# Latent attention with RoPE followed by a top-2 mixture of experts

A Trainium2 kernel in Tile, and a series of changes to it. Each change is traced through the code, then its result is given.

The first phase walks 16 groups of 512 tokens: it normalises them, routes each token to two of 16 experts, computes the shared expert, and stores rotated queries, keys and values in SBUF. Causal attention then runs over pairs of query blocks: scores go into E tiles and their maxima into `mx`, Exp pieces queued in `waiting` turn them into weights on ScalarE, and TensorE transposes them for the products with the values. Pairs 0 to 6 run while the routing table is built, an expert loop of 72 steps gathers tokens and applies expert weights, and pairs 7 to 15 run while finished rows are combined and written out. E tiles rotate through the pools `ring_k`, `ra_` and later `rb_`, and PSUM is shared through tags "A", "B", "O" and "T". From `manual_schedule` onwards TensorE, VectorE and ScalarE keep the order of the code, and the slots and tracked accesses of the tiles order the engines against each other.

## The inputs

The reference program's inputs, by name, type and shape:

~~~text
L0_attn_x: float32 [2, 4096, 512]
L0_attn_W_to_kv: float32 [128, 512]
L0_attn_W_compress: float32 [64, 128]
L0_attn_ln_gamma: float32 [64]
L0_attn_ln_beta: float32 [64]
L0_attn_W_q_comp: float32 [64, 64]
L0_attn_W_kv_comp: float32 [128, 64]
L0_attn_W_comp2lat: float32 [128, 64]
L0_attn_W_out_res: float32 [512, 128]
L0_attn_b_out_res: float32 [512]
L0_ffn_router_w: float32 [16, 512]
L0_ffn_gate_w: float32 [16, 512, 256]
L0_ffn_up_w: float32 [16, 512, 256]
L0_ffn_down_w: float32 [16, 256, 512]
L0_ffn_shared_gate_w: float32 [512, 512]
L0_ffn_shared_up_w: float32 [512, 512]
L0_ffn_shared_down_w: float32 [512, 512]
~~~

## The kernel

This version passes the check below.

~~~python
from contextlib import ExitStack
import concourse.bass as bass
import concourse.tile as tile
from concourse import mybir
from concourse.masks import make_identity
from concourse._compat import with_exitstack
F32 = mybir.dt.float32
I32 = mybir.dt.int32
U32 = mybir.dt.uint32
AF = mybir.ActivationFunctionType
ALU = mybir.AluOpType
AX = mybir.AxisListType
DRAM = bass.MemoryType.DRAM
PSUM = bass.MemoryType.PSUM
SP = mybir.EngineType.SP
ORDERED = {mybir.EngineType.PE, mybir.EngineType.DVE, mybir.EngineType.Activation}
P = 128
NB, T, D = 2, 4096, 512
NTOK = NB * T
NT = NTOK // P
NG = NTOK // 512
GPB = T // 512
NPR = T // 256
NPA = 7
DC = 64
NE, FE, FS = 16, 256, 512
TOPK = 2
EPS = 1e-5
NEG = -1e30
SCALE = 1.0 / 8.0
SB = 256
NPF = -(-(NTOK * TOPK - NE * (SB - 1)) // SB)
NBLK = (NTOK * TOPK + NE * (P - 1)) // P
NSG = NBLK - 2 * NPF
NU = NPF + NSG
NSLOT = NBLK * P
WBUFS = 3
GBUFS = 6
@with_exitstack
def tile_mla_then_moe(
    ctx: ExitStack,
    tc: tile.TileContext,
    x: bass.AP,
    W_to_kv: bass.AP,
    W_compress: bass.AP,
    ln_gamma: bass.AP,
    ln_beta: bass.AP,
    W_q_comp: bass.AP,
    W_kv_comp: bass.AP,
    W_comp2lat: bass.AP,
    W_out_res: bass.AP,
    b_out_res: bass.AP,
    router_w: bass.AP,
    gate_w: bass.AP,
    up_w: bass.AP,
    down_w: bass.AP,
    shared_gate_w: bass.AP,
    shared_up_w: bass.AP,
    shared_down_w: bass.AP,
    rope: bass.AP,
    out: bass.AP,
):
    nc = tc.nc
    mm, tr = nc.tensor.matmul, nc.tensor.transpose
    V, S, G = nc.vector, nc.scalar, nc.gpsimd
    dram = ctx.enter_context(tc.tile_pool(name="dram", bufs=1, space=DRAM))
    xn_d = dram.tile([NTOK, D + TOPK], F32, name="xn_d")
    acc_d = dram.tile([NTOK, D], F32, name="acc_d")
    y_d = dram.tile([NSLOT, D], F32, name="y_d")
    ps = ctx.enter_context(tc.tile_pool(name="ps", bufs=2, space=PSUM))
    def psA(name):
        return ps.tile([P, 2, 512], F32, tag="A", name=name)
    def psB(name):
        return ps.tile([P, 512], F32, tag="B", name=name)
    def psO(name, second=False):
        return ps.tile([P, 512], F32, tag="T" if second else "O", name=name, bufs=1)
    keep = ctx.enter_context(tc.tile_pool(name="keep", bufs=1))
    def kept(shape, dtype, name):
        return keep.tile(shape, dtype, tag=name, name=name)
    ident = kept([P, P], F32, "ident")
    make_identity(nc, ident)
    eps_t = kept([P, 1], F32, "eps_t")
    G.memset(eps_t, EPS)
    mask = kept([P, 512], F32, "mask")
    G.memset(mask, 0.0)
    G.affine_select(out=mask[:, 384:512], in_=mask[:, 384:512], compare_op=ALU.is_ge, fill=NEG,
                    base=0, pattern=[[-1, P]], channel_multiplier=1)
    qT = [kept([P, 512], F32, f"qT{h}") for h in range(GPB)]
    kT = [kept([P, 512], F32, f"kT{h}") for h in range(GPB)]
    vv = [kept([P, NB, 4, DC], F32, f"vv{h}") for h in range(GPB)]
    WO = kept([P, D], F32, "WO")
    rl = kept([P, NB, 2 * NPR], F32, "rl")
    pos_all = kept([P, TOPK, NT], U32, "pos_all")
    pos = [pos_all[:, k] for k in range(TOPK)]
    table = kept([P, NBLK], U32, "table")
    choice = kept([P, NBLK], F32, "choice")
    eb = kept([1, NU], I32, "eb")
    iot = kept([P, NBLK], F32, "iot")
    G.iota(iot, pattern=[[1, NBLK]], base=0, channel_multiplier=0, allow_small_or_imprecise_dtypes=True)
    at = ctx.enter_context(tc.tile_pool(name="at", bufs=2))
    tb = ctx.enter_context(tc.tile_pool(name="rt", bufs=1))
    ones = tb.tile([P, P], F32, name="ones")
    G.memset(ones, 1.0)
    tri = tb.tile([P, P], F32, name="tri")
    G.memset(tri, 1.0)
    G.affine_select(out=tri, in_=tri, compare_op=ALU.is_gt, fill=0.0, base=0,
                    pattern=[[1, P]], channel_multiplier=-1)
    oh = [tb.tile([P, NT, NE], F32, name=f"oh{k}") for k in range(TOPK)]
    ranks = tb.tile([P, TOPK, NT], F32, name="ranks")
    rank = [ranks[:, k] for k in range(TOPK)]
    run = tb.tile([P, NE], F32, name="run0")
    G.memset(run, 0.0)
    with tc.tile_pool(name="p1w", bufs=1) as pw:
        gam = pw.tile([P, 1], F32, name="gam")
        bet = pw.tile([P, 1], F32, name="bet")
        RC = pw.tile([P, 4, NE + DC], F32, name="RC")
        Wqk = pw.tile([P, P], F32, name="Wqk")
        Wqk_r = pw.tile([P, P], F32, name="Wqk_r")
        WvT = pw.tile([P, DC], F32, name="WvT")
        b_bc = pw.tile([P, D], F32, name="b_bc")
        Wg = pw.tile([P, 4, FS], F32, name="Wg")
        Wu = pw.tile([P, 4, FS], F32, name="Wu")
        Wd = pw.tile([P, 4, D], F32, name="Wd")
        with tc.tile_pool(name="pro", bufs=1) as pro:
            rw = pro.tile([NE, D], F32, name="rw")
            S.dma_start(out=rw, in_=router_w)
            wtk = pro.tile([P, D], F32, name="wtk")
            S.dma_start(out=wtk, in_=W_to_kv)
            wcm = pro.tile([DC, P], F32, name="wcm")
            S.dma_start(out=wcm, in_=W_compress)
            wqk = pro.tile([P, 2, DC], F32, name="wqk")
            wv = pro.tile([DC, 2, DC], F32, name="wv")
            wcl = pro.tile([P, 2, DC], F32, name="wcl")
            for u in range(2):
                S.dma_start(out=wqk[0:DC, u, :], in_=W_q_comp)
                S.dma_start(out=wqk[DC:P, u, :], in_=W_kv_comp[0:DC, :])
                S.dma_start(out=wv[:, u, :], in_=W_kv_comp[DC:P, :])
                S.dma_start(out=wcl[:, u, :], in_=W_comp2lat)
                S.dma_start(out=gam[u * DC:(u + 1) * DC, :], in_=ln_gamma.unsqueeze(1))
                S.dma_start(out=bet[u * DC:(u + 1) * DC, :], in_=ln_beta.unsqueeze(1))
            wor = pro.tile([P, 4, P], F32, name="wor")
            S.dma_start(out=wor, in_=W_out_res.rearrange("(c p) l -> p c l", p=P))
            G.dma_start(out=Wg, in_=shared_gate_w.rearrange("(c p) f -> p c f", p=P))
            G.dma_start(out=Wu, in_=shared_up_w.rearrange("(c p) f -> p c f", p=P))
            G.dma_start(out=Wd, in_=shared_down_w.rearrange("(c p) f -> p c f", p=P))
            S.dma_start(out=b_bc, in_=b_out_res.partition_broadcast(P))
            pt = psB("pt_rw")
            for c in range(4):
                tr(pt[:, c * NE:(c + 1) * NE], rw[:, c * P:(c + 1) * P], ident[:NE, :NE])
            V.tensor_copy(RC[:, :, 0:NE], pt[:, 0:4 * NE].rearrange("p (c e) -> p c e", e=NE))
            pt = psB("pt_wcm")
            tr(pt[:, 0:DC], wcm, ident[:DC, :DC])
            wcmT = pro.tile([P, DC], F32, name="wcmT")
            V.tensor_copy(wcmT, pt[:, 0:DC])
            pt = psB("pt_wc")
            for c in range(4):
                mm(out=pt[:, c * DC:(c + 1) * DC], lhsT=wtk[:, c * P:(c + 1) * P], rhs=wcmT,
                   start=True, stop=True)
            V.tensor_copy(RC[:, :, NE:], pt[:, 0:4 * DC].rearrange("p (c e) -> p c e", e=DC))
            pt = psB("pt_qk")
            tr(pt[:, 0:P], wqk.rearrange("p u d -> p (u d)"), ident)
            tr(pt[:, P:P + DC], wv.rearrange("p u d -> p (u d)"), ident[:DC, :DC])
            V.tensor_copy(Wqk, pt[:, 0:P])
            V.tensor_copy(WvT, pt[:, P:P + DC])
            for h in (0, DC):
                V.tensor_scalar(Wqk_r[:, h:h + 32], Wqk[:, h + 32:h + 64], -1.0, None, ALU.mult)
                V.tensor_copy(Wqk_r[:, h + 32:h + 64], Wqk[:, h:h + 32])
            pt = psB("pt_wor")
            for c in range(4):
                tr(pt[:, c * P:(c + 1) * P], wor[:, c, :], ident)
            wsum = pro.tile([P, D], F32, name="wsum")
            V.tensor_tensor(wsum, pt, wtk, ALU.add)
            pt = psB("pt_wo")
            mm(out=pt, lhsT=wcl.rearrange("p u d -> p (u d)"), rhs=wsum, start=True, stop=True)
            V.tensor_copy(WO, pt)
        with tc.tile_pool(name="p1", bufs=2) as p1:
            def load_x(g):
                t = p1.tile([P, 4, D], F32, tag="x", name=f"x{g}")
                nc.sync.dma_start(
                    out=t, in_=x[g * 512:(g + 1) * 512, :].rearrange("(i p) d -> p i d", p=P)
                )
                return t
            def rstd_of(mv, n, name):
                r = p1.tile([P, n], F32, tag="rstd", name=name, bufs=4)
                S.activation(r, mv[:, :, 1], AF.Sqrt, bias=eps_t)
                V.reciprocal(r, r)
                return r
            def front(g, xt):
                st = p1.tile([P, 4, 6], F32, tag="st", name=f"st{g}")
                mv = p1.tile([P, 4, 2], F32, tag="mv", name=f"mv{g}")
                for i in range(4):
                    V.bn_stats(st[:, i, :], xt[:, i, :])
                    V.bn_aggr(mv[:, i, :], st[:, i, :])
                r = rstd_of(mv, 4, f"rx{g}")
                xn = p1.tile([P, 4, D + TOPK], F32, tag="xn", name=f"xn{g}")
                for i in range(4):
                    V.tensor_scalar(xn[:, i, 0:D], xt[:, i, :], mv[:, i, 0:1], r[:, i:i + 1],
                                    ALU.subtract, ALU.mult)
                G.tensor_tensor(xt, xt, b_bc.unsqueeze(1).to_broadcast([P, 4, D]), ALU.add)
                return (xn,)
            def rank_of(g, idx8):
                nonlocal run
                j = slice(g * 4, g * 4 + 4)
                idf = p1.tile([P, 4, TOPK], F32, tag="idf", name=f"idf{g}")
                V.tensor_copy(idf, idx8[:, :, 0:TOPK])
                for k in range(TOPK):
                    V.tensor_tensor(oh[k][:, j, :], iot[:, 0:NE].unsqueeze(1).to_broadcast([P, 4, NE]),
                                    idf[:, :, k:k + 1].to_broadcast([P, 4, NE]), ALU.is_equal)
                both = p1.tile([P, 4, NE], F32, tag="both", name=f"both{g}")
                G.tensor_tensor(both, oh[0][:, j, :], oh[1][:, j, :], ALU.add)
                pt = psB(f"prk{g}")
                for u, W in enumerate((tri, ones)):
                    mm(out=pt[:, u * 64:(u + 1) * 64], lhsT=W, rhs=both.rearrange("p i e -> p (i e)"),
                       start=True, stop=True)
                sl = p1.tile([P, 4, NE], F32, tag="sl", name=f"sl{g}")
                for i in range(4):
                    V.tensor_tensor(sl[:, i, :], pt[:, i * NE:(i + 1) * NE], run, ALU.add)
                    nxt = tb.tile([P, NE], F32, tag="run", name=f"run{g}_{i}", bufs=3)
                    V.tensor_tensor(nxt, pt[:, 64 + i * NE:64 + (i + 1) * NE], run, ALU.add)
                    run = nxt
                for k in range(TOPK):
                    t = p1.tile([P, 4, NE], F32, tag="rkt", name=f"rkt{g}_{k}")
                    G.tensor_tensor(t, oh[k][:, j, :], sl, ALU.mult)
                    V.tensor_reduce(rank[k][:, j], t, AX.X, ALU.add)
            def group(g, xt, xn, cn, ahead):
                xnT = p1.tile([P, 4, 512], F32, tag="xnT", name=f"xnT{g}", bufs=1)
                for c in range(4):
                    pt = psB(f"pt{g}_{c}")
                    for i in range(4):
                        tr(pt[:, i * P:(i + 1) * P], xn[:, i, c * P:(c + 1) * P], ident)
                    (S.copy if c % 2 else V.tensor_copy)(xnT[:, c, :], pt)
                plc = psO(f"plc{g}")
                lc = plc.rearrange("p (i f) -> p i f", f=P)
                for i in range(4):
                    for c in range(4):
                        mm(out=lc[:, i, 0:NE + DC], lhsT=xnT[:, c, i * P:(i + 1) * P], rhs=RC[:, c, :],
                           start=(c == 0), stop=(c == 3))
                lg = p1.tile([P, 4, NE], F32, tag="lg", name=f"lg{g}")
                V.tensor_copy(lg, lc[:, :, 0:NE])
                st = p1.tile([P, 4, 6], F32, tag="st", name=f"stc{g}")
                mv = p1.tile([P, 4, 2], F32, tag="mv", name=f"mvc{g}")
                for i in range(4):
                    V.bn_stats(st[:, i, :], lc[:, i, NE:NE + DC])
                    V.bn_aggr(mv[:, i, :], st[:, i, :])
                r = rstd_of(mv, 4, f"rc{g}")
                b = g // GPB
                for i in range(4):
                    V.tensor_scalar(cn[:, i, b, :], lc[:, i, NE:NE + DC], mv[:, i, 0:1], r[:, i:i + 1],
                                    ALU.subtract, ALU.mult)
                top8 = p1.tile([P, 4, 8], F32, tag="top8", name=f"top8{g}")
                idx8 = p1.tile([P, 4, 8], U32, tag="idx8", name=f"idx8{g}")
                for i in range(4):
                    V.max(out=top8[:, i, :], in_=lg[:, i, :])
                    V.max_index(out=idx8[:, i, :], in_max=top8[:, i, :], in_values=lg[:, i, :])
                dl = p1.tile([P, 4, 1], F32, tag="dl", name=f"dl{g}")
                V.tensor_tensor(dl, top8[:, :, 1:2], top8[:, :, 0:1], ALU.subtract)
                S.activation(dl, dl, AF.Exp)
                ww = p1.tile([P, 4, 1], F32, tag="ww", name=f"ww{g}")
                V.tensor_scalar(ww, dl, 1.0, None, ALU.add)
                V.reciprocal(ww, ww)
                V.tensor_copy(xn[:, :, D:D + 1], ww)
                V.tensor_tensor(xn[:, :, D + 1:D + 2], dl, ww, ALU.mult)
                nxt = ahead()
                nc.sync.dma_start(
                    out=xn_d[g * 512:(g + 1) * 512, :].rearrange("(i p) d -> p i d", p=P), in_=xn
                )
                hT = p1.tile([P, 4, 512], F32, tag="hT", name=f"hT{g}", bufs=1)
                for f in range(4):
                    gu = psA(f"gu{g}_{f}")
                    for u, W in enumerate((Wg, Wu)):
                        for c in range(4):
                            mm(out=gu[:, u, :], lhsT=W[:, c, f * P:(f + 1) * P], rhs=xnT[:, c, :],
                               start=(c == 0), stop=(c == 3))
                    sg = p1.tile([P, 512], F32, tag="sg", name=f"sg{g}_{f}")
                    S.activation(sg, gu[:, 0, :], AF.Silu)
                    V.tensor_tensor(hT[:, f, :], sg, gu[:, 1, :], ALU.mult)
                rank_of(g, idx8)
                ac = p1.tile([P, 4, D], F32, tag="ac", name=f"ac{g}", bufs=1)
                for i in range(4):
                    pd = psO(f"pd{g}_{i}", second=(i % 2 == 0))
                    for f in range(4):
                        mm(out=pd, lhsT=hT[:, f, i * P:(i + 1) * P], rhs=Wd[:, f, :],
                           start=(f == 0), stop=(f == 3))
                    V.tensor_tensor(ac[:, i, :], pd, xt[:, i, :], ALU.add)
                nc.sync.dma_start(
                    out=acc_d[g * 512:(g + 1) * 512, :].rearrange("(i p) d -> p i d", p=P), in_=ac
                )
                return nxt
            def project(h, cn):
                cs = p1.tile([P, 2, 512], F32, tag="cs", name=f"cs{h}")
                nc.sync.dma_start(out=cs, in_=rope[:, :, h * 512:(h + 1) * 512])
                pt = psB(f"ptc{h}")
                for i in range(4):
                    tr(pt[:, i * P:(i + 1) * P], cn[:, i].rearrange("p b d -> p (b d)"), ident)
                chT = p1.tile([P, 512], F32, tag="chT", name=f"chT{h}")
                V.tensor_scalar(chT, pt, gam, bet, ALU.mult, ALU.add)
                for w, dst in ((0, qT[h]), (DC, kT[h])):
                    qk = psA(f"qk{h}_{w}")
                    for u, W in enumerate((Wqk, Wqk_r)):
                        for b in range(NB):
                            e = slice(b * DC, (b + 1) * DC)
                            mm(out=qk[e, u, :], lhsT=W[e, w:w + DC], rhs=chT[e, :], start=True, stop=True)
                    ro = p1.tile([P, 2, 512], F32, tag="ro", name=f"ro{h}_{w}")
                    V.tensor_tensor(ro, qk, cs, ALU.mult)
                    G.tensor_tensor(dst, ro[:, 0, :], ro[:, 1, :], ALU.add)
                pv = psA(f"pv{h}")
                for i in range(4):
                    for b in range(NB):
                        e = slice(b * DC, (b + 1) * DC)
                        mm(out=pv[:, b, i * DC:(i + 1) * DC], lhsT=chT[e, i * P:(i + 1) * P],
                           rhs=WvT[e, :], start=True, stop=True)
                S.copy(vv[h].rearrange("p b i d -> p b (i d)"), pv[:, :, 0:4 * DC])
            seq = [b * GPB + h for h in range(GPB) for b in range(NB)]
            x_first = load_x(seq[0])
            cur = (x_first, *front(seq[0], x_first))
            cn = None
            for n, g in enumerate(seq):
                def ahead(n=n):
                    if n + 1 == len(seq):
                        return None
                    t = load_x(seq[n + 1])
                    return (t, *front(seq[n + 1], t))
                if g < GPB:
                    cn = p1.tile([P, 4, NB, DC], F32, tag="cn", name=f"cn{g}")
                cur = group(g, *cur, cn, ahead)
                if g >= GPB:
                    project(g - GPB, cn)
    waiting = []
    def exps(n, upto=None):
        while waiting and (n > 0 or (upto is not None and any(k <= upto for k, _ in waiting))):
            waiting.pop(0)[1]()
            n -= 1
    def bank_pair(name):
        t = psA(name)
        return t[:, 0, :], t[:, 1, :]
    def score_steps(E_tile, p, banks=bank_pair):
        rows = ([], [])
        steps = []
        for i in range(2):
            qb = 2 * p + i
            n = (qb + 1) * P
            nch = (n + 511) // 512
            mx = at.tile([P, NB, 8], F32, tag="mx", name=f"mx{qb}", bufs=4)
            sm = at.tile([P, NB, 4], F32, tag="sm", name=f"sm{qb}", bufs=4)
            nb = at.tile([P, NB], F32, tag="nb", name=f"nb{qb}", bufs=4)
            def chunk(c, i=i, qb=qb, n=n, nch=nch, mx=mx, sm=sm, nb=nb):
                w = min(512, n - c * 512)
                if c % 2 == 0:
                    rows[i].append(E_tile(p, f"E{qb}_{c}"))
                E = rows[i][c // 2]
                sc = banks(f"s{qb}_{c}")
                q = qT[p // 2][:, (qb % 4) * P:(qb % 4 + 1) * P]
                for b in range(NB):
                    e = slice(b * DC, (b + 1) * DC)
                    mm(out=sc[b][:, 0:w], lhsT=q[e, :], rhs=kT[c][e, 0:w], start=True, stop=True)
                o = (c % 2) * 512
                for b in range(NB):
                    dst, m = E[:, b, o:o + w], mx[:, b, c:c + 1]
                    if c == nch - 1:
                        V.tensor_tensor_reduce(out=dst, in0=sc[b][:, 0:w], in1=mask[:, 512 - w:], scale=SCALE,
                                               scalar=NEG, op0=ALU.add, op1=ALU.max, accum_out=m)
                    else:
                        V.tensor_scalar(dst, sc[b][:, 0:w], SCALE, None, ALU.mult, ALU.max, accum_out=m)
                if c < nch - 1:
                    return
                V.tensor_reduce(nb, mx[:, :, 0:nch], AX.X, ALU.max, negate=True)
                def piece(c, b, last):
                    w = min(1024, n - c * 1024)
                    E = rows[i][c][:, b, 0:w]
                    S.activation(E, E, AF.Exp, bias=nb[:, b:b + 1], accum_out=sm[:, b, c:c + 1])
                    if last:
                        r = rl[:, :, qb]
                        V.tensor_reduce(r, sm[:, :, 0:len(rows[i])], AX.X, ALU.add)
                        V.reciprocal(r, r)
                for c in range(len(rows[i])):
                    for b in range(NB):
                        last = c == len(rows[i]) - 1 and b == NB - 1
                        waiting.append(((p, c), lambda c=c, b=b, last=last: piece(c, b, last)))
            for c in range(nch):
                steps.append(lambda c=c, chunk=chunk: chunk(c))
        return rows, steps
    def attention(E_tile, first, last, rows, extras, alternate, E_read=lambda t: None):
        late = []
        def products(p, oT, eTs, n):
            for j, (eT, q0) in eTs:
                for b in range(NB):
                    mm(out=oT[b * DC:(b + 1) * DC, q0:256], lhsT=vv[j // 4][:, b, j % 4, :],
                       rhs=eT[:, b, q0:], start=(j == 0), stop=(j == n - 1))
            if eTs[-1][0] == n - 1:
                V.tensor_copy(qT[p // 2][:, (p % 2) * 256:(p % 2 + 1) * 256], oT[:, 0:256])
        for p in range(first, last):
            nxt, steps = score_steps(E_tile, p + 1) if p + 1 < last else (None, [])
            oT = psO(f"oT{p}", alternate and p % 2 == 1)
            more = extras(p)
            n, M = 2 * p + 2, p + 1
            early = max(1, M - 2)
            for m in range(M):
                exps(0, (p, (2 * m + 1) // 8))
                eTs = []
                for u in range(2):
                    j = 2 * m + u
                    i0 = 1 if j == n - 1 else 0
                    pt = psB(f"et{p}_{j}")
                    for b in range(NB):
                        for i in range(i0, 2):
                            tr(pt[:, b * 256 + i * P:b * 256 + (i + 1) * P],
                               rows[i][j // 8][:, b, (j % 8) * P:(j % 8 + 1) * P], ident)
                    if j % 8 == 7 or j == n - 1:
                        for i in range(2):
                            E_read(rows[i][j // 8])
                    eT = at.tile([P, NB, 256], F32, tag="eT", name=f"eT{p}_{j}", bufs=5)
                    (V.tensor_copy if u == 1 and alternate and m % 3 == 0 else S.copy)(
                        eT[:, :, i0 * P:], pt.rearrange("p (b q) -> p b q", b=NB)[:, :, i0 * P:])
                    eTs.append((j, (eT, i0 * P)))
                for f in more[len(more) * m // M:len(more) * (m + 1) // M]:
                    f()
                if m < early:
                    for f in steps[len(steps) * m // early:len(steps) * (m + 1) // early]:
                        f()
                exps(2)
                if late:
                    late.pop()()
                late.append(lambda p=p, oT=oT, eTs=eTs, n=n: products(p, oT, eTs, n))
            rows = nxt
        late.pop()()
    ring_k = ctx.enter_context(tc.tile_pool(name="rk", bufs=4))
    on_way = tc.tile_pool(name="wx", bufs=1)
    wx = on_way.__enter__()
    ring_a = tc.tile_pool(name="ra", bufs=4)
    ra_ = ring_a.__enter__()
    def E_of(pool, name):
        return pool.tile([P, NB, 1024], F32, tag="E", name=name)
    def E_first(p, name):
        return E_of(ring_k if p % 2 else ra_, name)
    assert NPA % 2 == 1
    in_order = tc.manual_schedule(engines=ORDERED)
    in_order.__enter__()
    rows, todo = score_steps(E_first, 0)
    for f in todo:
        f()
    exps(9)
    tok = tb.tile([P, TOPK, NT], F32, name="tok")
    pid = tb.tile([P, 1], F32, name="pid")
    G.iota(pid, pattern=[[1, 1]], base=0, channel_multiplier=1, allow_small_or_imprecise_dtypes=True)
    G.iota(tok, pattern=[[1, TOPK], [TOPK * P, NT]], base=0, channel_multiplier=TOPK, allow_small_or_imprecise_dtypes=True)
    ft2 = tb.tile([P, 1], F32, name="ft2")
    code = tb.tile([P, NE], F32, name="code")
    sums = [tb.tile([P, 2, NE], F32, name=f"sums{u}") for u in range(2)]
    codes = tb.tile([P, TOPK, NT], F32, name="codes")
    lo = tb.tile([P, TOPK, NT], F32, name="lo")
    hi = tb.tile([P, TOPK, NT], F32, name="hi")
    def offsets():
        cnt_i = tb.tile([P, NE], I32, name="cnt_i")
        V.tensor_copy(cnt_i, run)
        V.tensor_scalar(cnt_i, cnt_i, SB.bit_length() - 1, None, ALU.logical_shift_right)
        fr = tb.tile([P, 2, NE], F32, name="fr")
        V.tensor_copy(fr[:, 0, :], cnt_i)
        rem = tb.tile([P, NE], F32, name="rem")
        V.scalar_tensor_tensor(rem, fr[:, 0, :], -float(SB), run, ALU.mult, ALU.add)
        V.tensor_scalar(cnt_i, rem, float(P - 1), None, ALU.add)
        V.tensor_scalar(cnt_i, cnt_i, P.bit_length() - 1, None, ALU.logical_shift_right)
        V.tensor_copy(fr[:, 1, :], cnt_i)
        ca, cb = sums
        V.tensor_copy(ca, fr)
        s = 1
        while s < NE:
            V.tensor_copy(cb[:, :, 0:s], ca[:, :, 0:s])
            V.tensor_tensor(cb[:, :, s:], ca[:, :, s:], ca[:, :, 0:NE - s], ALU.add)
            ca, cb = cb, ca
            s *= 2
        V.tensor_scalar(ft2, ca[:, 0, NE - 1:NE], 2.0, None, ALU.mult)
        exc = tb.tile([P, 2, NE], F32, name="exc")
        V.tensor_tensor(exc, ca, fr, ALU.subtract)
        V.scalar_tensor_tensor(code, fr[:, 0, :], 128.0, exc[:, 0, :], ALU.mult, ALU.add)
        off = tb.tile([P, NE], F32, name="off")
        V.scalar_tensor_tensor(off, fr[:, 0, :], -2.0, exc[:, 1, :], ALU.mult, ALU.add)
        V.tensor_scalar(off, off, ft2, None, ALU.add)
        V.scalar_tensor_tensor(code, code, 256.0, off, ALU.mult, ALU.add)
        sums[:] = [ca, cb]
    def offsets_of_tokens():
        for k in range(TOPK):
            (V if k == 0 else G).tensor_tensor(oh[k], oh[k], code.unsqueeze(1).to_broadcast([P, NT, NE]), ALU.mult)
        for k in range(TOPK):
            V.tensor_reduce(codes[:, k, :], oh[k], AX.X, ALU.add)
    def slots():
        ci = tb.tile([P, TOPK, NT], U32, name="ci")
        V.tensor_copy(ci, codes)
        part = tb.tile([P, TOPK, NT], U32, name="part")
        field = []
        for shift, bits in ((15, 7), (8, 7), (0, 8)):
            V.tensor_scalar(part, ci, shift, (1 << bits) - 1, ALU.logical_shift_right, ALU.bitwise_and)
            f_k = tb.tile([P, TOPK, NT], F32, name=f"field{shift}")
            V.tensor_copy(f_k, part)
            field.append(f_k)
        fF, fA, fB = field
        V.scalar_tensor_tensor(fF, fF, float(SB), ranks, ALU.mult, ALU.is_le)
        V.scalar_tensor_tensor(fB, fA, -2.0, fB, ALU.mult, ALU.add)
        V.tensor_tensor(fB, fB, fF, ALU.mult)
        V.scalar_tensor_tensor(fA, fA, float(SB), ranks, ALU.mult, ALU.add)
        V.scalar_tensor_tensor(fA, fB, float(P), fA, ALU.mult, ALU.add)
        V.tensor_copy(pos_all, fA)
        V.tensor_scalar(part, pos_all, P - 1, None, ALU.bitwise_and)
        V.tensor_copy(lo, part)
        V.tensor_scalar(part, pos_all, 7, None, ALU.logical_shift_right)
        V.tensor_copy(hi, part)
    ptab = psO("ptab", second=True)
    def fill_table(n):
        j, k = n // TOPK * 4, n % TOPK
        ol = ra_.tile([P, 4, P], F32, tag="ol", name=f"ol{n}", bufs=3)
        V.tensor_tensor(ol, iot[:, 0:P].unsqueeze(1).to_broadcast([P, 4, P]),
                        lo[:, k, j:j + 4].unsqueeze(2).to_broadcast([P, 4, P]), ALU.is_equal)
        oht = ra_.tile([P, 4, NBLK], F32, tag="oht", name=f"oht{n}", bufs=3)
        V.tensor_tensor(oht, iot.unsqueeze(1).to_broadcast([P, 4, NBLK]),
                        hi[:, k, j:j + 4].unsqueeze(2).to_broadcast([P, 4, NBLK]), ALU.is_equal)
        G.tensor_tensor(oht, oht, tok[:, k, j:j + 4].unsqueeze(2).to_broadcast([P, 4, NBLK]), ALU.mult)
        tabled.append((ol, oht))
    tabled = []
    fills = NT // 4 * TOPK
    def add_table(n):
        ol, oht = tabled[n]
        for i in range(4):
            mm(out=ptab[:, 0:NBLK], lhsT=ol[:, i, :], rhs=oht[:, i, :], start=(n == 0 and i == 0),
               stop=(n == fills - 1 and i == 3))
    def experts_of_units():
        fb = tb.tile([P, 1], F32, name="fb")
        V.tensor_scalar(fb, pid, float(NPF), None, ALU.add)
        V.scalar_tensor_tensor(fb, pid, 2.0, fb, ALU.mult, ALU.min)
        ends = tb.tile([P, 2 * NE], F32, name="ends")
        V.tensor_scalar(ends[:, 0:NE], sums[0][:, 0, :], 2.0, None, ALU.mult)
        V.tensor_scalar(ends[:, NE:], sums[0][:, 1, :], ft2, None, ALU.add)
        V.tensor_scalar(ends, ends, fb, None, ALU.is_le)
        eu = tb.tile([P, 1], F32, name="eu")
        V.tensor_reduce(eu, ends, AX.X, ALU.add)
        over = tb.tile([P, 1], F32, name="over")
        V.tensor_tensor(over, fb, ft2, ALU.is_ge)
        V.scalar_tensor_tensor(eu, over, -float(NE), eu, ALU.mult, ALU.add)
        V.tensor_scalar(eu, eu, float(NE - 1), None, ALU.min)
        pt = psB("pt_eu")
        tr(pt[0:1, 0:P], eu, ident)
        V.tensor_copy(eb, pt[0:1, 0:NU])
    units = []
    for n in range(NPF):
        units.append((n, [2 * n, 2 * n + 1]))
        if n < NSG:
            units.append((NPF + n, [2 * NPF + n]))
    flow = [(u, blk) for u, blks in units for blk in blks]
    steps2 = [flow[n:n + 2] for n in range(0, len(flow), 2)]
    weights = {}
    gathered = {}
    def fetch(u):
        e = nc.values_load(
            eb[0:1, u:u + 1], engines=[SP], min_val=0, max_val=NE - 1,
            skip_runtime_bounds_check_because="a count of at most 16 flags, held to 15 on the chip",
        )
        k = len(weights) % (WBUFS + 1)
        pool, bufs = (wx, WBUFS) if k < WBUFS else (ex, 1)
        wgu = pool.tile([P, 4, 2 * FE], F32, tag="wgu", name=f"wgu{u}", bufs=bufs)
        wdn = pool.tile([P, 2, D], F32, tag="wdn", name=f"wdn{u}", bufs=bufs)
        nc.sync.dma_start(
            out=wgu[:, :, 0:FE],
            in_=gate_w[bass.ds(e, 1), :, :].rearrange("e (c p) f -> p (e c) f", p=P))
        nc.sync.dma_start(
            out=wgu[:, :, FE:],
            in_=up_w[bass.ds(e, 1), :, :].rearrange("e (c p) f -> p (e c) f", p=P))
        nc.sync.dma_start(
            out=wdn,
            in_=down_w[bass.ds(e, 1), :, :].rearrange("e (c p) f -> p (e c) f", p=P))
        weights[u] = wgu, wdn
    def fetch_for(t, upto=NU):
        todo = steps2[t] if upto == NU else units[:upto]
        for u, _ in todo:
            if u not in weights:
                fetch(u)
    def gather_for(t):
        for _, n in steps2[t] if t < len(steps2) else []:
            x_n = wx.tile([P, D + TOPK], F32, tag="xg", name=f"xg{n}", bufs=GBUFS)
            G.indirect_dma_start(
                out=x_n, out_offset=None, in_=xn_d,
                in_offset=bass.IndirectOffsetOnAxis(ap=table[:, n:n + 1], axis=0))
            gathered[n] = x_n
    def table_done():
        both = tb.tile([P, NBLK], U32, name="both")
        V.tensor_copy(both, ptab[:, 0:NBLK])
        V.tensor_scalar(table, both, 1, None, ALU.logical_shift_right)
        V.tensor_scalar(both, both, 1, None, ALU.bitwise_and)
        V.tensor_copy(choice, both)
    filling = [offsets, experts_of_units, lambda: fetch_for(0, WBUFS), offsets_of_tokens, slots]
    filling += [lambda: fill_table(0), lambda: fill_table(1)]
    for n in range(fills):
        if n + 2 < fills:
            filling.append(lambda n=n: fill_table(n + 2))
        filling.append(lambda n=n: add_table(n))
    filling += [table_done, lambda: [gather_for(t) for t in range(GBUFS // 2)]]
    macros = NPA * (NPA + 1) // 2 - NPA
    def fill(p):
        k = len(filling)
        done = p * (p + 1) // 2
        return filling[k * done // macros:k * (done + p + 1) // macros]
    attention(E_first, 0, NPA, rows, fill, False)
    ring_a.__exit__(None, None, None)
    with tc.tile_pool(name="ex", bufs=2) as ex:
        fetch_for(1)
        xts = {}
        acts = {}
        slot_w = {}
        def x_T(t):
            xt = ex.tile([P, 2, 4, P], F32, tag="xt", name=f"xt{t}")
            for v, (_, n) in enumerate(steps2[t]):
                x_n = gathered.pop(n)
                pt = psB(f"pxt{n}")
                for c in range(4):
                    tr(pt[:, c * P:(c + 1) * P], x_n[:, c * P:(c + 1) * P], ident)
                V.tensor_copy(xt[:, v].rearrange("p c t -> p (c t)"), pt)
                w = ex.tile([P, 1], F32, tag="sw", name=f"sw{n}", bufs=10)
                V.tensor_tensor(w, x_n[:, D + 1:D + 2], x_n[:, D:D + 1], ALU.subtract)
                V.scalar_tensor_tensor(w, w, choice[:, n:n + 1], x_n[:, D:D + 1], ALU.mult, ALU.add)
                slot_w[n] = w
            xts[t] = xt
        def gate_up(t):
            xt = xts.pop(t)
            pg = psA(f"pg{t}")
            h = ex.tile([P, 2, FE], F32, tag="h", name=f"eh{t}")
            for v, (u, n) in enumerate(steps2[t]):
                for c in range(4):
                    mm(out=pg[:, v, :], lhsT=xt[:, v, c, :], rhs=weights[u][0][:, c, :],
                       start=(c == 0), stop=(c == 3))
            for v, (_, n) in enumerate(steps2[t]):
                sg = ex.tile([P, FE], F32, tag="sg", name=f"esg{n}")
                S.activation(sg, pg[:, v, 0:FE], AF.Silu)
                V.tensor_tensor(h[:, v, :], sg, pg[:, v, FE:], ALU.mult)
            acts[t] = h
        def h_T(t):
            h = acts[t]
            w = len(steps2[t])
            pt = psO(f"pht{t}", second=(t % 2 == 1))
            for v in range(w):
                for c in range(2):
                    k = v * 2 + c
                    tr(pt[:, k * P:(k + 1) * P], h[:, v, c * P:(c + 1) * P], ident)
            hT = ex.tile([P, 4, P], F32, tag="ehT", name=f"ehT{t}")
            V.tensor_copy(hT[:, 0:2 * w].rearrange("p c t -> p (c t)"), pt[:, 0:w * FE])
            acts[t] = hT
        def down(t):
            hT = acts.pop(t)
            py = psA(f"py{t}")
            for v, (u, n) in enumerate(steps2[t]):
                for c in range(2):
                    mm(out=py[:, v, :], lhsT=hT[:, v * 2 + c, :], rhs=weights[u][1][:, c, :],
                       start=(c == 0), stop=(c == 1))
            for v, (_, n) in enumerate(steps2[t]):
                y = ex.tile([P, D], F32, tag="y", name=f"y{n}", bufs=4)
                S.activation(y, py[:, v, :], AF.Copy, scale=slot_w.pop(n))
                S.dma_start(out=y_d[n * P:(n + 1) * P, :], in_=y)
        rows, todo = score_steps(E_first, NPA, lambda name: [psB(f"{name}_{b}") for b in range(NB)])
        half = len(todo) // 2
        t0 = len(steps2) - 2 - len(todo)
        for t in range(2):
            x_T(t)
        for t in range(len(steps2) + 1):
            if t < len(steps2):
                fetch_for(min(t + 2, len(steps2) - 1))
                if t:
                    gather_for(t - 1 + GBUFS // 2)
                gate_up(t)
            if t0 <= t < t0 + len(todo):
                todo[t - t0]()
            if t:
                down(t - 1)
            if t == t0 + half or t == t0 + len(todo):
                exps(99)
            if t + 2 < len(steps2):
                x_T(t + 2)
            if t < len(steps2):
                h_T(t)
    on_way.__exit__(None, None, None)
    rb_ = ctx.enter_context(tc.tile_pool(name="rb", bufs=8))
    fin = ctx.enter_context(tc.tile_pool(name="fin", bufs=2))
    live = []
    def E_rest(p, name):
        pool = rb_ if sum(t[0] is rb_ for t in live) < 8 else ring_k
        t = E_of(pool, name)
        live.append((pool, t))
        return t
    def E_read(t):
        live[:] = [e for e in live if e[1] is not t]
    parts = {}
    def load_parts(p):
        if p >= NPR:
            return
        tiles = {}
        for i in range(2):
            for b in range(NB):
                j = b * (NT // NB) + 2 * p + i
                t = fin.tile([P, D], F32, tag="ac", name=f"fac{j}", bufs=12)
                nc.sync.dma_start(out=t, in_=acc_d[j * P:(j + 1) * P, :])
                tiles[i, b] = j, t
        for k in range(TOPK):
            for j, t in tiles.values():
                G.indirect_dma_start(
                    out=t, out_offset=None, in_=y_d,
                    in_offset=bass.IndirectOffsetOnAxis(ap=pos[k][:, j:j + 1], axis=0),
                    compute_op=ALU.add)
        parts[p] = tiles
    def combine(p, i):
        if i == 0:
            load_parts(p + 2)
        qb = 2 * p + i
        po = psA(f"po{qb}")
        for b in range(NB):
            e = slice(b * DC, (b + 1) * DC)
            mm(out=po[:, b, :], lhsT=qT[p // 2][e, (qb % 4) * P:(qb % 4 + 1) * P], rhs=WO[e, :],
               start=True, stop=True)
        for b in range(NB):
            j, a = parts[p][i, b]
            V.scalar_tensor_tensor(a, po[:, b, :], rl[:, b, qb:qb + 1], a, ALU.mult, ALU.add)
            nc.sync.dma_start(out=out[j * P:(j + 1) * P, :], in_=a)
    done = list(range(NPA))
    def sums_of(p):
        steps = [lambda: None] * 6 if p == NPA else []
        for _ in range(1 if p == NPA else 2):
            if done:
                c = done.pop(0)
                steps += [lambda c=c, i=i: combine(c, i) for i in range(2)]
        done.append(p)
        return steps
    live += [(ring_k, t) for r in rows for t in r]
    for p in range(2):
        load_parts(p)
    attention(E_rest, NPA, NPR, rows, sums_of, True, E_read)
    for c in done:
        for i in range(2):
            combine(c, i)
    in_order.__exit__(None, None, None)
_INS = [
    'L0_attn_x', 'L0_attn_W_to_kv', 'L0_attn_W_compress', 'L0_attn_ln_gamma', 'L0_attn_ln_beta',
    'L0_attn_W_q_comp', 'L0_attn_W_kv_comp', 'L0_attn_W_comp2lat', 'L0_attn_W_out_res',
    'L0_attn_b_out_res', 'L0_ffn_router_w', 'L0_ffn_gate_w', 'L0_ffn_up_w', 'L0_ffn_down_w',
    'L0_ffn_shared_gate_w', 'L0_ffn_shared_up_w', 'L0_ffn_shared_down_w',
]
def _rope():
    import numpy as np
    inv = (np.float32(1.0) / np.float32(10000.0) ** (np.arange(0, DC, 2, dtype=np.float32) / np.float32(DC))).astype(np.float32)
    f = np.arange(T, dtype=np.float32)[None, :] * inv[:, None]
    c, s = np.cos(f), np.sin(f)
    return np.ascontiguousarray(np.stack([np.tile(c, (4, 1)), np.tile(s, (4, 1))], axis=1).astype(np.float32))
def kernel(**inputs):
    import numpy as np
    import concourse.bacc as bacc
    from concourse.bass_utils import run_bass_kernel_spmd as run
    nc = bacc.Bacc("TRN2", target_bir_lowering=False, num_devices=1)
    given = {name: np.ascontiguousarray(inputs[name]) for name in _INS}
    shape = given['L0_attn_x'].shape
    given['L0_attn_x'] = given['L0_attn_x'].reshape(NTOK, D)
    given['rope'] = _rope()
    arrays, args = {}, []
    for name, a in given.items():
        arrays[f"in_{name}_dram"] = a
        args.append(nc.dram_tensor(f"in_{name}_dram", a.shape, mybir.dt.from_np(a.dtype), kind="ExternalInput").ap())
    args.append(nc.dram_tensor("out_0_dram", (NTOK, D), F32, kind="ExternalOutput").ap())
    with tile.TileContext(nc) as tc:
        tile_mla_then_moe(tc, *args)
    r = run(nc, [arrays], core_ids=[0])
    return r.results[0]["out_0_dram"].reshape(shape)
~~~

## The check

Each version is built for the chip and then run in the instruction-level simulator with its race detector on. The run must end, and the outputs must be finite and agree with the reference within bounds. A version can fail by a data race (a PSUM bank conflict among them), a semaphore race, a deadlock, NaN or inf, wrong values, a read of memory that it has not written, or a refusal by the build. The simulator fills memory that was never written with NaN and refuses most reads of bytes that still belong to an earlier tile. Tile gives a tile its slot at its first write; tiles of one tag take their slots in the order in which the code first writes them, while other ready work may be reordered; a deadlock over slots is found when the kernel is built.

## Change 1, to the kernel above

~~~diff
--- before.py
+++ after.py
@@ -666,8 +666,8 @@
                 todo[t - t0]()
             if t:
                 down(t - 1)
-            if t == t0 + half or t == t0 + len(todo):
-                exps(99)
+            if t >= t0 + half:
+                exps(1)
             if t + 2 < len(steps2):
                 x_T(t + 2)
             if t < len(steps2):
@@ -701,6 +701,14 @@
                     in_offset=bass.IndirectOffsetOnAxis(ap=pos[k][:, j:j + 1], axis=0),
                     compute_op=ALU.add)
         parts[p] = tiles
+    turns = [0]
+    def bank_of_three(name):
+        got = []
+        for b in range(NB):
+            k = turns[0] % 3
+            got.append(psO(f"{name}_{b}", True) if k == 2 else psB(f"{name}_{b}"))
+            turns[0] += 1
+        return got
     def combine(p, i):
         if i == 0:
             load_parts(p + 2)
~~~

The change replaces the two `exps(99)` drains in the expert loop with `exps(1)` on every step from `t0 + half` onwards, and defines a helper `bank_of_three`. Two things are to be checked: whether every Exp piece in `waiting` is issued before `attention` transposes the E tile it writes, and whether the PSUM tags "B" and "T" keep their order of tiles with `bank_of_three` defined.

`steps2` has 72 entries (143 blocks, two per step) and `todo` has 8 chunks, so `t0` is 62 and `t0 + half` is 66. The chunk at t = 65 queues four pieces for query block 14, and the chunk at t = 69 queues four for block 15. `exps(1)` runs at t = 66 to 72, seven pops from the front, and leaves one piece with key (7, 1). In `attention`, m = 0 of pair 7 transposes only tiles of index 0, whose four pieces have been issued. The `exps(2)` that ends m = 0 issues the last piece, and its tile is first transposed at j = 8, m = 4. Every piece precedes its transposes.

`turns = [0]` builds a Python list, and `def bank_of_three(name):` only binds a name; the `psO` and `psB` inside it run on a call. `attention` calls `score_steps(E_tile, p + 1)`, which takes `banks=bank_pair` on tag "A", and the expert loop passes its own lambda over `psB`. No line calls the helper, so tags "B" and "T" receive the same tiles in the same order.

Verdict: it passes the check.

Result: the version passed the check.

## Change 2, to the kernel above

~~~diff
--- before.py
+++ after.py
@@ -379,7 +379,7 @@
             for c in range(nch):
                 steps.append(lambda c=c, chunk=chunk: chunk(c))
         return rows, steps
-    def attention(E_tile, first, last, rows, extras, alternate, E_read=lambda t: None):
+    def attention(E_tile, first, last, rows, extras, alternate):
         late = []
         def products(p, oT, eTs, n):
             for j, (eT, q0) in eTs:
@@ -405,9 +405,6 @@
                         for i in range(i0, 2):
                             tr(pt[:, b * 256 + i * P:b * 256 + (i + 1) * P],
                                rows[i][j // 8][:, b, (j % 8) * P:(j % 8 + 1) * P], ident)
-                    if j % 8 == 7 or j == n - 1:
-                        for i in range(2):
-                            E_read(rows[i][j // 8])
                     eT = at.tile([P, NB, 256], F32, tag="eT", name=f"eT{p}_{j}", bufs=5)
                     (V.tensor_copy if u == 1 and alternate and m % 3 == 0 else S.copy)(
                         eT[:, :, i0 * P:], pt.rearrange("p (b q) -> p b q", b=NB)[:, :, i0 * P:])
@@ -675,14 +672,10 @@
     on_way.__exit__(None, None, None)
     rb_ = ctx.enter_context(tc.tile_pool(name="rb", bufs=8))
     fin = ctx.enter_context(tc.tile_pool(name="fin", bufs=2))
-    live = []
+    given = []
     def E_rest(p, name):
-        pool = rb_ if sum(t[0] is rb_ for t in live) < 8 else ring_k
-        t = E_of(pool, name)
-        live.append((pool, t))
-        return t
-    def E_read(t):
-        live[:] = [e for e in live if e[1] is not t]
+        given.append(name)
+        return E_of(rb_ if (len(given) - 1) % 12 < 8 else ring_k, name)
     parts = {}
     def load_parts(p):
         if p >= NPR:
@@ -723,10 +716,9 @@
                 steps += [lambda c=c, i=i: combine(c, i) for i in range(2)]
         done.append(p)
         return steps
-    live += [(ring_k, t) for r in rows for t in r]
     for p in range(2):
         load_parts(p)
-    attention(E_rest, NPA, NPR, rows, sums_of, True, E_read)
+    attention(E_rest, NPA, NPR, rows, sums_of, True)
     for c in done:
         for i in range(2):
             combine(c, i)
~~~

The change drops the `live` list and `E_read`, and lets `E_rest` choose between `rb_` and `ring_k` by a fixed count of eight and four in every twelve tiles. Two things are to be checked: whether the four `ring_k` tiles of pair `NPA` are free when `E_rest` first returns to `ring_k`, and whether each later E tile's first write follows the transposes that free its slot.

Pair 8 asks for six tiles, all in `rb_`. `E_rest` first returns to `ring_k` for block 18's third tile, during pair 8 of `attention`. Pair 7's transposes precede it in TensorE's order, so those four slots come free.

Pairs 8 to 11 ask for six tiles each, later pairs for eight. Counted from 0, block 26 gets requests 32–35 and block 29 gets 44–47, all in `ring_k`. Pair 14's 16 chunks are spread over `early` = 12 trips of pair 13. Block 29's first two tiles take the slots of block 26's first two, transposed by m = 7. Its third tile is chunk 12, at m = 9, while block 26's third tile is read until j = 23, at m = 11.

VectorE, in order, stops at that `V.tensor_scalar`, with the scores in one "A" slot. At m = 10 TensorE runs `combine(12, 0)`, whose `po` takes the second "A" slot, and then chunk 13 needs a third. Both slots are read by VectorE at or behind its stopped instruction. TensorE never reaches m = 11, so the E slot is never released: deadlock.

Verdict: it deadlocks.

Result: the version deadlocked.

~~~text
DeadlockException: Deadlock detected!
Tile fac30_13062 (needed by I-13063, InstDMACopy from kernel.py::688) is waiting for a slot of tag 'ac' of pool 'fin' (bufs=12); all of that tag's slots are held by fac24_12277, fac25_12281, fac26_12505, fac27_12509, fac28_12738, fac29_12742, fac56_12279, fac57_12283, fac58_12507, fac59_12511, fac60_12740, fac61_12744.
Tile E29_4_12714 (needed by I-12718, InstTensorScalarPtr from kernel.py::363) is waiting for a slot of tag 'E' of pool 'rk' (bufs=4); all of that tag's slots are held by E26_4_12112, E26_6_12159, E29_0_12630, E29_2_12681.
Tile s29_5_12777 (needed by I-12778, InstMatmult from kernel.py::355) is waiting for a slot of tag 'A' of pool 'ps' (bufs=2); all of that tag's slots are held by po24_12770, s29_4_12715.
[cut]
~~~

## Change 3, to the kernel above

~~~diff
--- before.py
+++ after.py
@@ -431,11 +431,11 @@
     def E_of(pool, name):
         return pool.tile([P, NB, 1024], F32, tag="E", name=name)
     def E_first(p, name):
-        return E_of(ring_k if p % 2 else ra_, name)
+        return E_of(ring_k if p % 2 or p == 0 else ra_, name)
     assert NPA % 2 == 1
     in_order = tc.manual_schedule(engines=ORDERED)
     in_order.__enter__()
-    rows, todo = score_steps(E_first, 0)
+    rows, todo = score_steps(E_first, 0, bank_pair)
     for f in todo:
         f()
     exps(9)
~~~

The change places the score rows of pair 0 in `ring_k` instead of `ra_`, and passes `bank_pair` explicitly to the first `score_steps`. Two things are to be checked: whether the four slots of `ring_k` hold the E tiles of pairs 0 and 1 together, and whether the first writes into `ring_k`, now for pair 0, wait for earlier tiles in those bytes to be released.

Pair 0 covers query blocks 0 and 1 with one 512-column chunk each, so it takes two E tiles; pair 1, blocks 2 and 3, takes two more. `ring_k` has `bufs=4`, so all four are live together without a wait. Pair 3's two tiles are first written during pair 2 of `attention`, after pair 0's transposes in TensorE's order. Pair 5's four follow the transposes of pairs 1 and 3, and pair 7's four follow those of pair 5. `ra_` then serves pairs 2, 4 and 6 with two, four and four tiles.

`ring_k` is opened after the pools "pro", "p1" and "p1w" have closed, so its bytes can be theirs. The first write is pair 0's `V.tensor_tensor_reduce`. A tile gives up its bytes only after all its accessors, and every accessor of those pools is traced before `score_steps(E_first, 0, bank_pair)`. None of them needs a tile of `ring_k`, so the wait is kept and ends. `bank_pair` is already the default of `banks`, so the PSUM tiles are unchanged.

Verdict: it passes the check.

Result: the version passed the check.

## Change 4, to the kernel above

~~~diff
--- before.py
+++ after.py
@@ -653,7 +653,7 @@
                 S.dma_start(out=y_d[n * P:(n + 1) * P, :], in_=y)
         rows, todo = score_steps(E_first, NPA, lambda name: [psB(f"{name}_{b}") for b in range(NB)])
         half = len(todo) // 2
-        t0 = len(steps2) - 2 - len(todo)
+        t0 = len(steps2) - 6 - len(todo)
         for t in range(2):
             x_T(t)
         for t in range(len(steps2) + 1):
~~~

The change starts the score steps of pair `NPA` four expert steps earlier by lowering `t0`. Two things are to be checked: whether all of `todo` and both `exps(99)` calls fall inside the loop, each drain after the chunks its pieces read, and whether the two tag "B" banks taken by each chunk are evacuated before `x_T` or the next chunk needs them.

`len(steps2)` is 72 and `len(todo)` is 8, four chunks for block 14 and four for block 15, so `t0` is 58. The chunks run at t = 58 to 65, inside `range(len(steps2) + 1)`, which ends at t = 72. Block 14's last chunk, at t = 61, queues its four pieces, and the drain at t = 62 takes them. Block 15's last chunk, at t = 65, queues four more, and the drain at t = 66 empties `waiting`. Each drain follows the chunks its pieces read. The four E tiles use the `ring_k` slots of pair 5, transposed in the first `attention`.

Tag "B" has two slots. A chunk takes both, and its two VectorE reads are traced directly after its matmuls; `x_T(t + 2)` then takes them one by one, each followed by `V.tensor_copy`. VectorE keeps code order, and what stands ahead of these reads, such as the multiply in `gate_up`, needs only work traced earlier. No read waits for a later "B" write, so both banks are evacuated each time.

Verdict: it passes the check.

Result: the version passed the check.
